# A change to a kernel

A Trainium2 kernel in raw Bass. Each change is traced through the code before it is run; then its result is given, and at the end why.

## The inputs

From the reference program:

~~~python
kernel_name = 'mk_seq_preln_d1_jaxref_r8_aaf74a'
_drawn_inputs = setup_inputs
def setup_inputs(seed: int=0):
    np.random.seed(seed)
    _w = jnp.asarray
    def _L0_attn_setup():
        import jax, jax.numpy as jnp
        import numpy as np
        import math
        N_HEADS, D_HEAD, D_MODEL = (16, 64, 128)
        B, S = (4, 256)
        NEG_MASK = -100000.0
        key = jax.random.key(seed)
        ks = jax.random.split(key, 9)
        bound = math.sqrt(6.0 / (D_MODEL + D_HEAD))
        def w(k):
            return jax.random.uniform(k, (N_HEADS, D_MODEL, D_HEAD), jnp.float32, -bound, bound)
        return {'x': jax.random.normal(ks[0], (B, S, D_MODEL), jnp.float32), 'Q_w': w(ks[1]), 'Q_b': jnp.zeros((N_HEADS, D_HEAD), jnp.float32), 'K_w': w(ks[2]), 'K_b': jnp.zeros((N_HEADS, D_HEAD), jnp.float32), 'V_w': w(ks[3]), 'V_b': jnp.zeros((N_HEADS, D_HEAD), jnp.float32), 'O_w': jax.random.uniform(ks[4], (N_HEADS, D_HEAD, D_MODEL), jnp.float32, -bound, bound), 'O_b': jnp.zeros((D_MODEL,), jnp.float32)}
    _L0_attn_in = _L0_attn_setup()
    def _L0_ffn_setup():
        import jax, jax.numpy as jnp
        import numpy as np
        E = 8
        H = 128
        D = 128
        TOP_K = 2
        key = jax.random.key(seed)
        k0, k1, k2, k3 = jax.random.split(key, 4)
        x = jax.random.normal(k0, (1, 256, H), dtype=jnp.float32)
        router_w = jax.random.normal(k1, (E, H), dtype=jnp.float32) * (1.0 / np.sqrt(H))
        up_proj = jax.random.normal(k2, (E, H, 2 * D), dtype=jnp.float32) * (1.0 / np.sqrt(H))
        down_proj = jax.random.normal(k3, (E, D, H), dtype=jnp.float32) * (1.0 / np.sqrt(D))
        return {'x': x, 'router_w': router_w, 'up_proj': up_proj, 'down_proj': down_proj}
    _L0_ffn_in = _L0_ffn_setup()
    _d = {'L0_attn_x': _L0_attn_in['x'], 'L0_attn_Q_w': _L0_attn_in['Q_w'], 'L0_attn_Q_b': _L0_attn_in['Q_b'], 'L0_attn_K_w': _L0_attn_in['K_w'], 'L0_attn_K_b': _L0_attn_in['K_b'], 'L0_attn_V_w': _L0_attn_in['V_w'], 'L0_attn_V_b': _L0_attn_in['V_b'], 'L0_attn_O_w': _L0_attn_in['O_w'], 'L0_attn_O_b': _L0_attn_in['O_b'], 'L0_ffn_router_w': _L0_ffn_in['router_w'], 'L0_ffn_up_proj': _L0_ffn_in['up_proj'], 'L0_ffn_down_proj': _L0_ffn_in['down_proj']}
    _x0 = _d['L0_attn_x']
    _d['L0_attn_x'] = jax.random.normal(jax.random.fold_in(jax.random.key(seed), 1), (4, 512, 128), dtype=_x0.dtype)
    del _x0
    return _d
def setup_inputs(seed=0):
    import zlib
    import numpy as np
    out = dict(_drawn_inputs(seed))
    spreads = {'L0_attn_Q_b': (0.0, 0.1),
     'L0_attn_K_b': (0.0, 0.1),
     'L0_attn_V_b': (0.0, 0.1),
     'L0_attn_O_b': (0.0, 0.1)}
    factors = {}
    for name, (base, spread) in spreads.items():
        noise = np.random.default_rng([zlib.crc32(name.encode()), seed]).standard_normal(out[name].shape)
        drawn = base * np.exp(spread * noise) if base else spread * noise
        out[name] = jnp.asarray(drawn.astype(out[name].dtype))
    for name, factor in factors.items():
        out[name] = (out[name] * factor).astype(out[name].dtype)
    return out
~~~

## The kernel

This version passes the check below. Parts that the changes do not touch are left out, as marked.

~~~python
from contextlib import ExitStack
import concourse.bass as bass
from concourse import mybir
F32 = mybir.dt.float32
F16 = mybir.dt.float16
BF16 = mybir.dt.bfloat16
ALU = mybir.AluOpType
ACT = mybir.ActivationFunctionType
AX_X = mybir.AxisListType.X
P = 128
WS = 16.0
EPS = 1e-5
NEG = -1e30
def build(nc, x, Q_w, Q_b, K_w, K_b, V_w, V_b, O_w, O_b, router_w, up_proj, down_proj, out):
    B, S, D = x.shape
    H, _, DH = Q_w.shape
    E, _, D2 = up_proj.shape
    assert D == P and 2 * DH == P and S == 4 * P and D2 == 2 * P and B == 4
    QT = S // P
    TILES = B * QT
    PAIRS = H // 2
    STEPS = PAIRS * B
    SC = WS * WS * DH ** 0.5
    VW = DH + 1
    VAL, MAX, ROW, EXP, ATT, STORE = 2, 2, 3, 4, 5, 6
    x_t = x.rearrange("b (t p) d -> p (b t) d", p=P)
    out_t = out.rearrange("b (t p) d -> p (b t) d", p=P)
    with ExitStack() as ctx:
        def sem(name):
            return ctx.enter_context(nc.semaphore(name))
# ... lines 31 to 55 left out
        identf = f32(cut(P), P)
# ... lines 57 to 61 left out
        mv = f32(cut(TILES * 2), TILES, 2)
        rstd = f32(cut(TILES), TILES)
        xTh = f16(cut(TILES * P // 2), TILES * P)
        xTl = f16(cut(TILES * P // 2), TILES * P)
        wqh, wql, wkh, wkl, wvh, wvl = (f16(cut(H * DH // 2), PAIRS, P) for _ in range(6))
        Vh = f16(cut(4 * QT * 2 * VW // 2), 4, QT, 2, VW)
        Vl = f16(cut(4 * QT * 2 * DH // 2), 4, QT, 2, DH)
        later_at = cut(8192)
        at_at = cut(PAIRS * TILES * P)
        ATh = f16(at_at, PAIRS, B, S)
        ATl = f16(at_at + PAIRS * TILES * P // 2, PAIRS, B, S)
        stack_at = cut(4 * 2 * 4 * S // 2)
        KLO, KHI, QHL, QSH = range(4)
# ... lines 75 to 78 left out
        P32 = f32(p32_at, 4, S)
        ph_at = cut(2 * 2 * 5 * S // 2)
        Ph = f16(ph_at, 2, 5, S)
        Pl = f16(ph_at + 2 * 5 * S // 2, 2, 5, S)
# ... lines 83 to 88 left out
        An = f32(cut(S), QT, P)
        xraw = f32(at_at, TILES, P)
        wraw = [f32(at_at + TILES * P + i * H * DH, PAIRS, P) for i in range(3)]
        xn = f32(at_at + TILES * P + 3 * H * DH, TILES, P)
        small = f32(at_at + 2 * TILES * P + 3 * H * DH, P)
        raw2 = f32(later_at, 4 * 1024)
        oraw = raw2[:, 0:PAIRS * P]
        upraw = raw2[:, 1024:1024 + E * D2]
        dnraw = raw2[:, 3072:3072 + E * P]
        w2_at = later_at + 4096
# ... lines 99 to 104 stand in the diff
        obb = f32(stack_at + 2048, P)
        sil = f32(p32_at, 2, S)
        h32 = f32(p32_at + 2 * S, 2, S)
        hh = f16(ph_at, 4, S)
        hl = f16(ph_at + 4 * S // 2, 4, S)
        gl_at = ph_at + 4 * S
        G = [f32(gl_at + i * TILES * E, TILES, E) for i in range(8)]
        g1 = [f32(gl_at + 8 * TILES * E + i * TILES, TILES) for i in range(4)]
        assert gl_at + 8 * TILES * E + 4 * TILES < at[0] and stack_at + 2 * TILES * P + P <= src_at
        OUT_BANK = [0, 4, 0, 4]
        ROUT_BANK = [5, 4]
        X2_BANK = [2, 3, 6, 7]
        XT_BANK = [6, 7, 2, 3]
        bank = [ctx.enter_context(nc.psum_tensor(f"bank{i}", [P, 512], F32)) for i in range(8)]
        proj_b = bank[0:2]
        st_b = bank[2:4]
        sn_b = bank[4:6]
        o_b = bank[6:8]
        x_in = [sem(f"x_in{b}") for b in range(B)]
        w_in = [sem(f"w_in{i}") for i in range(3)]
        small_in = sem("small_in")
        ident_done, const_done = sem("ident_done"), sem("const_done")
        stat_done, ln_done = sem("stat_done"), sem("ln_done")
        sd_done, rs_done = sem("sd_done"), sem("rs_done")
        xt_mm, xh_done, xl_done = sem("xt_mm"), sem("xh_done"), sem("xl_done")
        cols_mm, cols_done = sem("cols_mm"), sem("cols_done")
        wh_done, wl_done = sem("wh_done"), sem("wl_done")
        v_mm, vh_done, vl_done = sem("v_mm"), sem("vh_done"), sem("vl_done")
        qkbias_done, vbias_done = sem("qkbias_done"), sem("vbias_done")
        proj_mm, hi_done, lo_done = sem("proj_mm"), sem("hi_done"), sem("lo_done")
        dup_done = [sem("dup_done0"), sem("dup_done1")]
# ... lines 136 to 146 stand in the diff
        stat2_done, sd2_done, rs2_done, ln2_done = sem("stat2_done"), sem("sd2_done"), sem("rs2_done"), sem("ln2_done")
        x2t_mm, x2h_done, x2l_done = sem("x2t_mm"), sem("x2h_done"), sem("x2l_done")
        rout_mm, chain, gexp_in, gexp_done, gate_done = (
            sem("rout_mm"), sem("chain"), sem("gexp_in"), sem("gexp_done"), sem("gate_done"))
        up_mm, sil_done, h_done, hh_done, hl_done = (
            sem("up_mm"), sem("sil_done"), sem("h_done"), sem("hh_done"), sem("hl_done"))
        dn_mm, acc_done, out_done = sem("dn_mm"), sem("acc_done"), sem("out_done")
        def count(n, per, plus):
            k, c = n
            return k * (B * per) + (per * c + plus)
        def halfcount(n, per, plus):
            k, c = n
            return k * (B // 2 * per) + (per * (c // 2) + plus)
        def wait(eng, s, value):
            if not isinstance(value, int) or value > 0:
                eng.wait_ge(s, value)
        def live(n):
            k, c = n
# ... lines 165 to 170 stand in the diff
        def pipeline(eng, step, between=None):
            for c in range(STORE):
                if between:
                    between(c)
                step((0, c))
            with eng.Fori(1, PAIRS - 1) as k:
                for c in range(STORE - B, STORE):
                    step((k, c))
            for c in range(STORE - B, STORE + B):
                if between:
                    between(B * (PAIRS - 1) + c)
                step((PAIRS - 1, c))
        def pipeline_moe(eng, step, lag, between=None):
            for c in range(B):
# ... lines 185 to 187 left out
            with eng.Fori(1, E) as e:
                for c in range(B):
                    step((e, c))
            for c in range(lag):
                step((E, c))
        SN = [[(0, 3, 0)], [(0, 2, 0), (0, 0, 384)], [(1, 3, 0)], [(1, 2, 0), (1, 0, 384)], [(0, 1, 0), (1, 1, 256)]]
        SN_CUM = [1, 3, 4, 6, 8]
        ST = [[(0, 0, 0)], [(0, 1, 0), (0, 3, 384)], [(1, 0, 0)], [(1, 1, 0), (1, 3, 384)], [(0, 2, 0), (1, 2, 256)]]
        PH_ACT = [0, 1, 2, 4]
        def ph_wait(eng, n, u):
            if u in PH_ACT:
                eng.wait_ge(pha_done, count(n, len(PH_ACT), PH_ACT.index(u) + 1))
# ... lines 200 to 205 stand in the diff
                    if h == head and key_tile == j:
                        a = first + (i - j) * P
                        return tile[:, n[1] % 2, u, a:a + P]
        block = ctx.enter_context(nc.Block())
        @block.sync
        def _(sp):
            def load_x(b):
                sp.dma_start(xraw[:, QT * b:QT * b + QT, :], x_t[:, QT * b:QT * b + QT, :]).then_inc(x_in[b], 16)
# ... lines 214 to 227 left out
            def step(s):
                m = minus(s, ROW)
                if live(m):
                    sp.wait_ge(mrow_done, count(m, 1, 1))
                    sp.dma_start(stack[DH:DH + 1, m[1] % 4, QSH, :, :].rearrange("p h (t q) -> p (h t) q", t=QT),
                                 mrow[0:8, m[1] % 2, :]).then_inc(shift_in[m[1] % 2], 16)
                if live(s):
                    r, p = s[1] % 4, s[1] % 2
                    if isinstance(s[0], int):
                        sp.wait_ge(lo_done, count(s, 2, 2))
                    wait(sp, st_mm, count(s, 5, -15))
                    for h in range(2):
                        own = slice(DH * h, DH * h + DH)
                        sp.dma_start(stack[0:DH, r, 0:3, h, :], halves[own, p, 0:3, :]).then_inc(dup_done[p], 16)
# ... lines 242 to 257 stand in the diff
                if c == STEPS + 2:
                    sp.wait_ge(st_mm, 5 * (STEPS - 2))
                    sp.dma_start(obb[:, :], O_b.rearrange("(a m) -> a m", a=1).broadcast_to([P, D])).then_inc(x2_in, 16)
            sp.wait_ge(const_done, 1)
            pipeline(sp, step, prepare)
            for b in range(B):
                sp.wait_ge(acc_done, 4 * B * (E - 1) + 4 * (b + 1))
                sp.dma_start(out_t[:, QT * b:QT * b + QT, :], x1[:, QT * b:QT * b + QT, :]).then_inc(out_done, 16)
            sp.wait_ge(out_done, 16 * B)
        @block.gpsimd
        def _(pool):
# ... lines 269 to 271 left out
            g.memset(identf, 0.0).then_inc(ident_done, 1)
            pool.wait_ge(ident_done, 2)
            g.affine_select(out=identf, in_=identf, compare_op=ALU.not_equal, fill=1.0, base=0,
# ... lines 275 to 278 left out
            g.affine_select(out=mask[:, S - P:S], in_=mask[:, S - P:S], compare_op=ALU.is_ge, fill=NEG, base=0,
# ... lines 280 to 288 left out
                g.memset(stack[DH:DH + 1, :, KLO, h, :], SC).then_inc(ident_done, 1)
            pool.wait_ge(ident_done, 10)
            g.memset(dummy[:, 1:2], 0.0).then_inc(const_done, 1)
            pool.wait_ge(const_done, 1)
            pool.wait_ge(wvs_done, 1)
# ... lines 294 to 304 stand in the diff
                    g.tensor_tensor(Pl[:, n[1] % 2, u, :], P32[:, (5 * n[1] + u) % 4, :], Ph[:, n[1] % 2, u, :],
                                    ALU.subtract).then_inc(pl_done, 1)
                if live(m):
                    slot = (5 * m[1] + w) % 4
                    if len(ST[w]) == 1:
                        v, pattern = P32[:, slot, 0:P], [[1, P]]
                    else:
                        a = ST[w][1][2] // P
                        v = P32[:, slot, :].rearrange("p (a q) -> p a q", q=P)[:, 0:a + 1:a, :]
                        pattern = [[0, 2], [1, P]]
                    g.affine_select(out=v, in_=v, compare_op=ALU.is_ge, fill=0.0, base=0, pattern=pattern,
                                    channel_multiplier=-1).then_inc(tri_done, 1)
            def step(s):
                m, n = minus(s, EXP), minus(s, EXP + 1)
# ... lines 319 to 323 left out
            def moe(n):
                if live(n):
                    pool.wait_ge(hh_done, count(n, 1, 1))
                    wait(pool, dn_mm, count(n, 1, -3))
                    g.tensor_tensor(hl[:, n[1] % 4, :], h32[:, n[1] % 2, :], hh[:, n[1] % 4, :],
                                    ALU.subtract).then_inc(hl_done, 1)
            for c in range(B):
                moe((0, c))
            with pool.Fori(1, E) as e:
                for c in range(B):
                    moe((e, c))
        @block.scalar
        def _(act):
# ... lines 337 to 339 left out
            def weights_high(i):
                src = wraw[i].rearrange("p a n -> p (a n)")
                act.wait_ge(w_in[i], 16)
                a.activation((wqh, wkh, wvh)[i].rearrange("p a n -> p (a n)"), src,
                             ACT.Identity, scale=WS).then_inc(wh_done, 1)
                if i == 2:
                    a.activation(src, src, ACT.Identity, scale=WS).then_inc(wvs_done, 1)
            def normalise(b, src, dst, ready, done):
                act.wait_ge(ready, 2 * (b + 1))
                for t in range(QT * b, QT * b + QT):
                    a.activation(dst[:, t, :], src[:, t, :], ACT.Identity, bias=mv[:, t, 0:1],
                                 scale=rstd[:, t:t + 1]).then_inc(done, 1)
            def root(b, ready, done):
                act.wait_ge(ready, 9 * (b + 1))
                a.activation(rstd[:, QT * b:QT * b + QT], rstd[:, QT * b:QT * b + QT], ACT.Sqrt).then_inc(done, 1)
            def x_high(b):
                act.wait_ge(xt_mm, b + 1)
                a.activation(xTh[:, S * b:S * b + S], bank[XT_BANK[b]][:, :], ACT.Identity).then_inc(xh_done, 1)
# ... lines 358 to 362 left out
            a.activation(cols.rearrange("p a n -> p (a n)"), bank[4][:, 0:32], ACT.Identity, scale=WS).then_inc(cols_done, 1)
            act.wait_ge(cols_done, 2)
            a.activation(routh, cols[:, 3, :], ACT.Identity).then_inc(cols_done, 1)
# ... lines 366 to 368 left out
            def prepare(c):
# ... lines 370 to 373 left out
                    normalise(2, xraw, xn, rs_done, ln_done)
                if c == 2:
                    x_high(2)
                    root(3, stat_done, sd_done)
# ... lines 378 to 400 stand in the diff
                if u == PH_ACT[0]:
                    wait(act, av_mm, count(m, 2, -2))
                act.wait_ge(tri_done, count(m, 5, u + 1))
                a.activation(Ph[:, m[1] % 2, u, :], P32[:, idx % 4, :], ACT.Identity).then_inc(pha_done, 1)
            def step(s):
                v, w, m, n, t = (minus(s, d) for d in (VAL, ROW, EXP, EXP + 1, STORE))
                if live(w):
                    act.wait_ge(mt_mm, count(w, 1, 1))
                    wait(act, shift_in[w[1] % 2], halfcount(w, 16, 0))
                    a.activation(mrow[0:8, w[1] % 2, :], sn_b[(5 * w[1] + 4) % 2][0:8, 0:P],
                                 ACT.Identity).then_inc(mrow_done, 1)
# ... lines 412 to 421 left out
                if live(v):
                    act.wait_ge(v_mm, count(v, 1, 1))
                    wait(act, av_mm, count(v, 2, -6))
                    a.activation(Vh[:, v[1] % 4, :, :, 0:DH],
                                 proj_b[0][:, :].rearrange("p (t h d) -> p t h d", t=QT, h=2),
                                 ACT.Identity).then_inc(vh_done, 1)
# ... lines 428 to 436 left out
                if live(t):
                    a.activation(ATh[:, k, b, :], proj_b[1][:, :], ACT.Identity,
# ... lines 439 to 444 left out
            def halves_high(s, i):
                r = s[1] % 2
                if s[1] % B == 0 and i == 0:
                    act.wait_ge(qkbias_done, where(s)[0] + 1)
                act.wait_ge(proj_mm, count(s, 2, i + 1))
                if i == 0:
                    wait(act, dup_done[r], halfcount(s, 96, 0))
                a.activation(halves[:, r, (2, 1)[i], :], proj_b[i][:, :], ACT.Identity,
# ... lines 453 to 455 left out
            def x2_high(b):
                act.wait_ge(x2t_mm, b + 1)
                a.activation(xTh[:, S * b:S * b + S], bank[X2_BANK[b]][:, :], ACT.Identity).then_inc(x2h_done, 1)
            def gate_exp(i):
# ... lines 460 to 471 stand in the diff
                    x2_high(B - 1)
                    gate_exp(1)
            def silu(n):
                act.wait_ge(up_mm, count(n, 2, 1))
                wait(act, h_done, count(n, 1, -1))
                a.activation(sil[:, n[1] % 2, :], bank[n[1] % 2][:, :], ACT.Silu, scale=1.0 / WS).then_inc(sil_done, 1)
            def hhigh(n):
                act.wait_ge(h_done, count(n, 1, 1))
                wait(act, dn_mm, count(n, 1, -3))
                a.activation(hh[:, n[1] % 4, :], h32[:, n[1] % 2, :], ACT.Identity).then_inc(hh_done, 1)
            def moe(n):
                if live(n):
                    silu(n)
                m = minus(n, 1)
# ... lines 486 to 489 left out
        def _(dve):
# ... lines 491 to 496 left out
            def statistics(b, src, done):
                for t in range(QT * b, QT * b + QT):
                    v.bn_stats(stats[:, t, :], src[:, t, :]).then_inc(done, 1)
                dve.wait_ge(done, 9 * b + QT)
                for t in range(QT * b, QT * b + QT):
                    v.bn_aggr(mv[:, t, :], stats[:, t, :]).then_inc(done, 1)
                dve.wait_ge(done, 9 * b + 2 * QT)
                v.tensor_scalar(rstd[:, QT * b:QT * b + QT], mv[:, QT * b:QT * b + QT, 1], EPS, None,
                                ALU.add).then_inc(done, 1)
            def inverse(b, root_done, done):
                tiles = slice(QT * b, QT * b + QT)
# ... lines 508 to 510 left out
                v.scalar_tensor_tensor(mv[:, tiles, 0], mv[:, tiles, 0], -1.0, rstd[:, tiles],
                                       ALU.mult, ALU.mult).then_inc(done, 1)
# ... lines 513 to 516 left out
            def x_low(b):
                dve.wait_ge(xh_done, b + 1)
                v.tensor_tensor(xTl[:, S * b:S * b + S], bank[XT_BANK[b]][:, :], xTh[:, S * b:S * b + S],
                                ALU.subtract).then_inc(xl_done, 1)
            def weights_low(i):
                hi, lo = ((wqh, wql), (wkh, wkl))[i]
                dve.wait_ge(wh_done, 1 + i)
                v.scalar_tensor_tensor(lo.rearrange("p a n -> p (a n)"), wraw[i].rearrange("p a n -> p (a n)"), WS,
                                       hi.rearrange("p a n -> p (a n)"), ALU.mult, ALU.subtract).then_inc(wl_done, 1)
# ... lines 526 to 531 left out
            v.tensor_tensor(routl, cols[:, 3, :], routh, ALU.subtract).then_inc(cols_done, 1)
            def prepare(c):
                if c == 1:
                    x_low(1)
                    layernorm(2)
                if c == 2:
                    x_low(2)
# ... lines 539 to 560 stand in the diff
                if b == 0:
                    dve.wait_ge(xob_done, 1)
                v.scalar_tensor_tensor(x1[:, tiles, :], bank[OUT_BANK[b]][:, :].rearrange("p (t d) -> p t d", t=QT),
                                       1.0 / (WS * WS), xres[:, tiles, :], ALU.mult, ALU.add).then_inc(x1_done, 1)
                dve.wait_ge(x1_done, b + 1)
                statistics(b, x1, stat2_done)
            def maxima(m, g):
                r = m[1] % 2
                if g == 0:
                    wait(dve, mt_mm, count(m, 1, -1))
                dve.wait_ge(sn_mm, count(m, 5, g + 1))
                idx = 5 * m[1] + g
                wait(dve, max_done, count(m, 8, ([0] + SN_CUM)[g]))
                v.memset(dummy[:, 3:4], 0.0)
                for h, i, first in SN[g]:
                    n = P * (i + 1)
                    v.tensor_tensor_reduce(junk[:, idx % 2, first:first + n], sn_b[idx % 2][:, first:first + n],
                                           mask[:, S - n:S], -1.0 / SC, 3e38, ALU.add, ALU.min,
                                           mneg[:, r, QT * h + i:QT * h + i + 1]).then_inc(max_done, 1)
            def high(m, u):
                dve.wait_ge(tri_done, count(m, 5, u + 1))
                if u == min(set(range(5)) - set(PH_ACT)):
                    wait(dve, av_mm, count(m, 2, -2))
                v.tensor_copy(Ph[:, m[1] % 2, u, :], P32[:, (5 * m[1] + u) % 4, :]).then_inc(phd_done, 1)
            def halves_low(s, i):
                hi, lo = ((2, 3), (1, 0))[i]
                r = s[1] % 2
                if i == 0:
                    wait(dve, dup_done[r], halfcount(s, 96, 0))
                dve.wait_ge(hi_done, count(s, 2, i + 1))
# ... lines 591 to 597 stand in the diff
                    k, b = where(t)
                    if b == 0:
                        wait(dve, ath_done, count(t, 1, 0))
                        wait(dve, atl_done, count(t, 1, 0))
                        v.tensor_scalar(bias[:, 2:3], cols[:, 2, bass.ds(k, 1)], 1.0, None,
                                        ALU.mult).then_inc(vbias_done, 1)
                    for h in range(2):
                        v.reciprocal(rec[:, QT * h:QT * h + QT],
                                     o_b[h][:, 0:QT * VW].rearrange("p (t c) -> p t c", t=QT)[:, :, DH]).then_inc(rec_done, 1)
                    dve.wait_ge(rec_done, count(t, 2, 2))
                    wait(dve, at_mm, count(t, 1, 0))
                    for h in range(2):
                        v.tensor_tensor(An[:, :, DH * h:DH * h + DH],
                                        o_b[h][:, 0:QT * VW].rearrange("p (t c) -> p t c", t=QT)[:, :, 0:DH],
                                        rec[:, QT * h:QT * h + QT].unsqueeze(2).broadcast_to([P, QT, DH]),
# ... lines 613 to 618 stand in the diff
                    v.tensor_scalar(bias[:, 0:2], cols[:, 0:2, bass.ds(k, 1)].rearrange("p a n -> p (a n)"),
                                    1.0, None, ALU.mult).then_inc(qkbias_done, 1)
                    dve.wait_ge(qkbias_done, k + 1)
                if live(w):
                    maxima(w, 0)
# ... lines 624 to 631 left out
                if live(vv):
                    dve.wait_ge(vh_done, count(vv, 1, 1))
                    v.tensor_tensor(Vl[:, vv[1] % 4, :, :, :],
                                    proj_b[0][:, :].rearrange("p (t h d) -> p t h d", t=QT, h=2),
                                    Vh[:, vv[1] % 4, :, :, 0:DH], ALU.subtract).then_inc(vl_done, 1)
                if live(w):
                    maxima(w, 3)
                if live(t):
# ... lines 640 to 645 stand in the diff
                return where(n)[0]
            dve.wait_ge(const_done, 1)
            pipeline(dve, step, prepare)
            def x2_low(b):
                dve.wait_ge(x2h_done, b + 1)
                v.tensor_tensor(xTl[:, S * b:S * b + S], bank[X2_BANK[b]][:, :], xTh[:, S * b:S * b + S],
                                ALU.subtract).then_inc(x2l_done, 1)
            def gates(i):
                n = TILES // 2
                tiles = slice(n * i, n * i + n)
                logit, shifted, ex, first, cand, second, rest, order = (t[:, tiles, :] for t in G)
                top, top2, best, total = (t[:, tiles] for t in g1)
                logit = bank[ROUT_BANK[i]][:, 0:E * n].rearrange("p (t e) -> p t e", e=E)
                def over_e(t):
                    return t.unsqueeze(2).broadcast_to([P, n, E])
                dve.wait_ge(rout_mm, n * (i + 1))
                link(v.tensor_reduce(top, logit, AX_X, ALU.max))
                v.tensor_tensor(shifted, logit, over_e(top), ALU.subtract).then_inc(gexp_in, 1)
                dve.wait_ge(gexp_in, i + 1)
                link(v.scalar_tensor_tensor(cand, shifted, 0.0, order, ALU.is_ge, ALU.mult))
                link(v.tensor_reduce(best, cand, AX_X, ALU.max))
                link(v.tensor_tensor(first, cand, over_e(best), ALU.is_ge))
                link(v.scalar_tensor_tensor(rest, first, NEG, shifted, ALU.mult, ALU.add))
                link(v.tensor_reduce(top2, rest, AX_X, ALU.max))
                link(v.tensor_tensor(cand, rest, over_e(top2), ALU.is_ge))
                link(v.tensor_tensor(cand, cand, order, ALU.mult))
                link(v.tensor_reduce(best, cand, AX_X, ALU.max))
                link(v.tensor_tensor(second, cand, over_e(best), ALU.is_ge))
                link(v.tensor_tensor(first, first, second, ALU.add))
                dve.wait_ge(gexp_done, i + 1)
                link(v.tensor_tensor(ex, ex, first, ALU.mult))
                link(v.tensor_reduce(total, ex, AX_X, ALU.add))
                link(v.reciprocal(total, total))
                v.scalar_tensor_tensor(G[0][:, tiles, :], ex, 1.0 / (WS * WS), over_e(total),
                                       ALU.mult, ALU.mult).then_inc(gate_done, 1)
# ... lines 681 to 692 stand in the diff
                if c == 2:
                    x2_low(B - 1)
                    gates(1)
                    dve.wait_ge(gate_done, 2)
            def moe(n):
                if live(n):
                    dve.wait_ge(up_mm, count(n, 2, 2))
                    wait(dve, hl_done, count(n, 1, -1))
                    dve.wait_ge(sil_done, count(n, 1, 1))
                    v.tensor_tensor(h32[:, n[1] % 2, :], bank[2 + n[1] % 2][:, :], sil[:, n[1] % 2, :],
                                    ALU.mult).then_inc(h_done, 1)
                m = minus(n, 2)
                if live(m):
                    e, b = where(m)
                    dve.wait_ge(dn_mm, count(m, 1, 1))
                    wait(dve, acc_done, count(m, 4, -8))
                    for t in range(QT):
                        tile = QT * b + t
                        v.scalar_tensor_tensor(x1[:, tile, :], bank[6 + m[1] % 2][:, P * t:P * t + P],
                                               G[0][:, tile, bass.ds(e, 1)], x1[:, tile, :],
                                               ALU.mult, ALU.add).then_inc(acc_done, 1)
            pipeline_moe(dve, moe, 2, prepare2)
        @block.tensor
        def _(pe):
            def three(dst, ah, al, bh, bl, first=True, last=True):
                pe.matmul(dst, ah, bh, start=first, stop=False)
                pe.matmul(dst, ah, bl, start=False, stop=False)
                return pe.matmul(dst, al, bh, start=False, stop=last)
            def x_transposed(b):
                pe.wait_ge(ln_done, QT * (b + 1))
                for t in range(QT):
                    mm = pe.transpose(bank[XT_BANK[b]][:, P * t:P * t + P], xn[:, QT * b + t, :], identf)
                mm.then_inc(xt_mm, 1)
            pe.wait_ge(ident_done, 3)
            x_transposed(0)
            pe.wait_ge(small_in, 64)
            pe.transpose(bank[4][:, 0:32], small[0:32, :], identf[0:32, 0:32]).then_inc(cols_mm, 1)
            def prepare(c):
                if c == 2:
# ... lines 732 to 743 stand in the diff
                    tok = slice(P * t, P * t + P)
                    mm = three(bank[OUT_BANK[b]][:, P * t:P * t + P], ATh[:, c, b, tok], ATl[:, c, b, tok],
                               oh[:, c, :], ol[:, c, :], first=(c == 0), last=(c == PAIRS - 1))
                mm.then_inc(o_mm, 1)
            def project(s, i):
                k, b = where(s)
                if i == 0:
                    wait(pe, vl_done, count(s, 1, -VAL))
                else:
                    wait(pe, atl_done, count(s, 1, -STORE))
                if i == 0:
                    wait(pe, lo_done, count(s, 2, -1))
                else:
                    wait(pe, lo_done, count(s, 2, 0))
                if isinstance(s[0], int) and s[0] == 0:
                    pe.wait_ge(xl_done, b + 1)
                    pe.wait_ge(wl_done, i + 1)
                rows = slice(S * b, S * b + S)
                wh, wl = ((wqh, wql), (wkh, wkl))[i]
                three(proj_b[i][:, :], wh[:, k, :], wl[:, k, :], xTh[:, rows], xTl[:, rows]).then_inc(proj_mm, 1)
            def values(v):
                k, b = where(v)
                s = (v[0], v[1] + VAL)
                pe.wait_ge(lo_done, count(s, 2, 1) if live(s) else 2 * STEPS)
                wait(pe, vl_done, count(v, 1, 0))
                if isinstance(v[0], int) and v[0] == 0:
                    pe.wait_ge(wvl_done, 1)
                for t in range(QT):
                    tok = slice(S * b + P * t, S * b + P * t + P)
                    mm = three(proj_b[0][:, P * t:P * t + P], xTh[:, tok], xTl[:, tok], wvh[:, k, :], wvl[:, k, :])
                mm.then_inc(v_mm, 1)
            def scores_t(m, u):
# ... lines 776 to 778 left out
                wait(pe, exp_done, count(m, 5, u - 1))
                for h, j, first in ST[u]:
                    keys, rows = slice(P * j, P * j + P), slice(P * j, S)
                    dst = st_b[idx % 2][:, first:first + S - P * j]
                    st = stack[:, r, :, h]
                    pe.matmul(dst, st[:, KHI, keys], st[:, QHL, rows], start=True, stop=False)
                    mm = pe.matmul(dst, st[:, KLO, keys], st[:, QSH, rows], start=False, stop=True)
                mm.then_inc(st_mm, 1)
            def scores_n(m, g):
# ... lines 788 to 790 left out
                if g == 1:
                    wait(pe, mrow_done, count(m, 1, 0))
                wait(pe, max_done, count(m, 8, ([-2, 0] + SN_CUM)[g]))
                for h, i, first in SN[g]:
                    st = stack[:, r, :, h]
                    mm = pe.matmul(sn_b[idx % 2][:, first:first + P * (i + 1)], st[:, QHL, P * i:P * i + P],
# ... lines 797 to 803 stand in the diff
                    dst = o_b[h][:, VW * i:VW * i + VW]
                    for j in range(i + 1):
                        vh, vl = Vh[:, m[1] % 4, j, h, :], Vl[:, m[1] % 4, j, h, :]
                        ph, pl = p_block(Ph, m, h, j, i), p_block(Pl, m, h, j, i)
                        pe.matmul(dst, ph, vh, start=(j == 0), stop=False)
                        pe.matmul(dst[:, 0:DH], ph, vl, start=False, stop=False)
                        mm = pe.matmul(dst, pl, vh, start=False, stop=(j == i))
                mm.then_inc(av_mm, 1)
            def step(s):
                v, w, x, m, a, t = (minus(s, d) for d in (VAL, MAX, ROW, EXP, ATT, STORE))
# ... lines 814 to 817 left out
                if live(x):
                    pe.wait_ge(max_done, count(x, 8, 8))
                    pe.transpose(sn_b[(5 * x[1] + 4) % 2][0:8, 0:P], mneg[:, x[1] % 2, :], identf).then_inc(mt_mm, 1)
# ... lines 821 to 835 left out
                if live(t):
                    pe.wait_ge(norm_done, count(t, 2, 2))
                    wait(pe, lo_done, count(s, 2, 2) if live(s) else 2 * STEPS)
                    wait(pe, atl_done, count(t, 1, 0))
                    for q in range(QT):
# ... lines 841 to 846 stand in the diff
                    scores_t(m, 3)
                if live(a):
                    attend(a, 0)
                if live(w):
                    scores_n(w, 4)
                if live(a):
                    attend(a, 1)
                project_out(s, 2)
                if live(m):
# ... lines 856 to 866 stand in the diff
                    pe.wait_ge(x1_done, B)
                for t in range(QT * b, QT * b + QT):
# ... lines 869 to 890 stand in the diff
            def up(n):
                e, b = where(n)
                rows = slice(S * b, S * b + S)
                if isinstance(e, int) and e == 0:
                    pe.wait_ge(x2l_done, b + 1)
                wait(pe, h_done, count(n, 1, -1))
                for i in range(2):
                    cs = slice(P * i, P * i + P)
                    three(bank[2 * i + n[1] % 2][:, :], uph[:, e, cs], upl[:, e, cs],
                          xTh[:, rows], xTl[:, rows]).then_inc(up_mm, 1)
            def down(m):
                e, b = where(m)
                pe.wait_ge(hl_done, count(m, 1, 1))
                wait(pe, acc_done, count(m, 4, -4))
                for t in range(QT):
                    tok = slice(P * t, P * t + P)
                    mm = three(bank[6 + m[1] % 2][:, tok], hh[:, m[1] % 4, tok], hl[:, m[1] % 4, tok],
                               dnh[:, e, :], dnl[:, e, :])
                mm.then_inc(dn_mm, 1)
            def moe(n):
                if live(n):
                    up(n)
# ... lines 913 to 919 stand in the diff
_OUTS = [((4, 512, 128), 'float32')]
def kernel(**inputs):
    import numpy as _np
    import concourse.bacc as _bacc
# ... lines 924 to 938 left out
~~~

## The check

Each version is built for the chip and then run in the instruction-level simulator with its race detector on. The run must end, and the outputs must be finite and agree with the reference within bounds. A version can fail by a data race, a semaphore race, a deadlock, NaN or inf, wrong values, a read of memory that it has not written, or a refusal by the build. The simulator fills memory that was never written with NaN and refuses most reads of bytes that still belong to an earlier tile.

## Change 1, to the kernel above

~~~diff
--- before.py
+++ after.py
@@ -99,6 +99,8 @@
         oh, ol = (f16(w2_at + i * 512, PAIRS, P) for i in range(2))
         uph, upl = (f16(w2_at + 1024 + i * 1024, E, D2) for i in range(2))
         dnh, dnl = (f16(w2_at + 3072 + i * 512, E, P) for i in range(2))
+        LATER = [(oraw, oh, ol), (upraw[:, 0:1024], uph[:, 0:E // 2, :], upl[:, 0:E // 2, :]),
+                 (upraw[:, 1024:2048], uph[:, E // 2:E, :], upl[:, E // 2:E, :]), (dnraw, dnh, dnl)]
         x1 = f32(stack_at + 2048 + P, TILES, P)
         xn2 = f32(src_at, TILES, P)
         xres = f32(stack_at, TILES, P)
@@ -136,11 +138,12 @@
         shift_in = [sem("shift_in0"), sem("shift_in1")]
         sn_mm, max_done, mt_mm, mrow_done = sem("sn_mm"), sem("max_done"), sem("mt_mm"), sem("mrow_done")
         st_mm, exp_done, tri_done = sem("st_mm"), sem("exp_done"), sem("tri_done")
-        pha_done, phd_done, pl_done = sem("pha_done"), sem("phd_done"), sem("pl_done")
+        pha_done, phd_done, pl_done, pld_done = sem("pha_done"), sem("phd_done"), sem("pl_done"), sem("pld_done")
         av_mm, rec_done, norm_done = sem("av_mm"), sem("rec_done"), sem("norm_done")
         at_mm, ath_done, atl_done = sem("at_mm"), sem("ath_done"), sem("atl_done")
-        x2_in, w2_in = sem("x2_in"), [sem(f"w2_in{i}") for i in range(3)]
-        w2h_done, w2l_done = sem("w2h_done"), sem("w2l_done")
+        x2_in, w2_in = sem("x2_in"), [sem(f"w2_in{i}") for i in range(4)]
+        w2h_done, w2s_done = sem("w2h_done"), sem("w2s_done")
+        w2lp_done, w2ld_done = sem("w2lp_done"), sem("w2ld_done")
         xob_done = sem("xob_done")
         wvs_done, wvl_done = sem("wvs_done"), sem("wvl_done")
         o_mm, x1_done = sem("o_mm"), sem("x1_done")
@@ -165,6 +168,9 @@
             return not isinstance(k, int) or 0 <= B * k + c < STEPS
         def minus(n, d):
             return (n[0], n[1] - d)
+        def prev(n):
+            k, c = minus(n, 1)
+            return (k + c // B, c % B) if isinstance(k, int) else (k, c)
         def where(n):
             k, c = n
             return k + c // B, c % B
@@ -200,6 +206,18 @@
             else:
                 rest = [w for w in range(5) if w not in PH_ACT]
                 eng.wait_ge(phd_done, count(n, len(rest), rest.index(u) + 1))
+        SHARED = STEPS - B
+        PL_DVE = [1, 3]
+        PL_POOL = [0, 2, 4]
+        def shared(n):
+            return isinstance(n[0], int) and B * n[0] + n[1] >= SHARED
+        def low_wait(eng, n, u):
+            if not shared(n):
+                wait(eng, pl_done, count(n, 5, u + 1))
+            elif u in PL_DVE:
+                eng.wait_ge(pld_done, len(PL_DVE) * (B * n[0] + n[1] - SHARED) + PL_DVE.index(u) + 1)
+            else:
+                eng.wait_ge(pl_done, 5 * SHARED + len(PL_POOL) * (B * n[0] + n[1] - SHARED) + PL_POOL.index(u) + 1)
         def p_block(tile, n, head, j, i):
             for u, parts in enumerate(ST):
                 for h, key_tile, first in parts:
@@ -242,16 +260,16 @@
                         sp.dma_start(stack[0:DH, r, QSH, h, :], halves[own, p, 2, :]).then_inc(dup_done[p], 16)
                         sp.dma_start(stack[DH:P, r, 1:3, h, :], halves[own, p, 1:4:2, :]).then_inc(dup_done[p], 16)
             def prepare(c):
-                if c == 2:
+                half = slice(E // 2 * (c - 2), E // 2 * (c - 1))
+                if c == 1:
                     sp.dma_start(oraw.rearrange("p (a m) -> p a m", a=PAIRS),
                                  O_w.rearrange("(a h) d m -> (h d) a m", h=2)).then_inc(w2_in[0], 16)
-                if c in (4, 5):
-                    half = slice(E // 2 * (c - 4), E // 2 * (c - 3))
+                if c in (2, 3):
                     sp.dma_start(upraw.rearrange("p (e n) -> p e n", e=E)[:, half, :],
-                                 up_proj[half].rearrange("e h n -> h e n")).then_inc(w2_in[1], 16)
-                if c == STEPS:
+                                 up_proj[half].rearrange("e h n -> h e n")).then_inc(w2_in[c - 1], 16)
+                if c == 4:
                     sp.dma_start(dnraw.rearrange("p (e n) -> p e n", e=E),
-                                 down_proj.rearrange("e h n -> h e n")).then_inc(w2_in[2], 16)
+                                 down_proj.rearrange("e h n -> h e n")).then_inc(w2_in[3], 16)
                 if c == STEPS + 1:
                     sp.wait_ge(st_mm, 5 * (STEPS - 3))
                     sp.dma_start(xres[:, :, :], x_t).then_inc(x2_in, 16)
@@ -294,11 +312,18 @@
             pool.wait_ge(wh_done, 3)
             g.tensor_tensor(wvl.rearrange("p a n -> p (a n)"), wraw[2].rearrange("p a n -> p (a n)"),
                             wvh.rearrange("p a n -> p (a n)"), ALU.subtract).then_inc(wvl_done, 1)
+            def later_low(i):
+                raw, hi, lo = LATER[i]
+                pool.wait_ge(w2s_done, i + 1)
+                g.tensor_tensor(lo.rearrange("p a n -> p (a n)"), raw, hi.rearrange("p a n -> p (a n)"),
+                                ALU.subtract).then_inc(w2lp_done, 1)
+            later_low(0)
+            later_low(1)
             def low_then_tri(lo, mask_of):
                 (n, u), (m, w) = lo, mask_of
                 if live(m):
                     pool.wait_ge(exp_done, count(m, 5, w + 1))
-                if live(n):
+                if live(n) and not (shared(n) and u in PL_DVE):
                     if u == 0:
                         wait(pool, av_mm, count(n, 2, -2))
                     ph_wait(pool, n, u)
@@ -378,23 +403,28 @@
                     normalise(3, xraw, xn, rs_done, ln_done)
                 if c == 3:
                     x_high(3)
+                    later_high(0)
+                if c == 4:
+                    later_high(1)
                 if c == 5:
-                    later_high(0)
-                if c == STEPS + 2:
-                    later_high(1)
-                if c == STEPS + 3:
                     later_high(2)
+                    later_high(3)
                 if c == STEPS + 5:
                     root(0, stat2_done, sd2_done)
                     normalise(0, x1, xn2, rs2_done, ln2_done)
             def later_high(i):
-                raw, dst = ((oraw, oh), (upraw, uph), (dnraw, dnh))[i]
-                act.wait_ge(w2_in[i], (16, 32, 16)[i])
+                raw, dst, _ = LATER[i]
+                act.wait_ge(w2_in[i], 16)
                 a.activation(dst.rearrange("p a n -> p (a n)"), raw, ACT.Identity, scale=WS).then_inc(w2h_done, 1)
+                if i < 2:
+                    a.activation(raw, raw, ACT.Identity, scale=WS).then_inc(w2s_done, 1)
             def expo(m, u):
                 idx = 5 * m[1] + u
                 act.wait_ge(st_mm, count(m, 5, u + 1))
-                wait(act, pl_done, count(m, 5, u - 3))
+                if u == 4:
+                    low_wait(act, m, 0)
+                elif live(minus(m, 1)):
+                    low_wait(act, prev(m), u + 1)
                 a.activation(P32[:, idx % 4, :], st_b[idx % 2][:, :], ACT.Exp, scale=1.0 / SC).then_inc(exp_done, 1)
             def high(m, u):
                 idx = 5 * m[1] + u
@@ -460,12 +490,10 @@
                 tiles = slice(TILES // 2 * i, TILES // 2 * i + TILES // 2)
                 act.wait_ge(gexp_in, i + 1)
                 a.activation(G[2][:, tiles, :], G[1][:, tiles, :], ACT.Exp, scale=1.0 / WS).then_inc(gexp_done, 1)
-            x2_high(0)
             for b in range(1, B):
                 root(b, stat2_done, sd2_done)
                 normalise(b, x1, xn2, rs2_done, ln2_done)
-                if b < B - 1:
-                    x2_high(b)
+                x2_high(b - 1)
             gate_exp(0)
             def prepare2(c):
                 if c == 2:
@@ -539,22 +567,30 @@
                     layernorm(3)
                 if c == 3:
                     x_low(3)
-                if c == 5:
-                    later_low(0)
-                if c == STEPS + 2:
-                    later_low(1)
-                if c == STEPS + 3:
-                    later_low(2)
-                    dve.wait_ge(x2_in, 32)
-                    v.tensor_tensor(xres, xres, obb.unsqueeze(1).broadcast_to([P, TILES, P]), ALU.add).then_inc(xob_done, 1)
                 if c == STEPS + 5:
                     residual(0)
                     inverse(0, sd2_done, rs2_done)
             def later_low(i):
-                raw, hi, lo = ((oraw, oh, ol), (upraw, uph, upl), (dnraw, dnh, dnl))[i]
+                raw, hi, lo = LATER[i]
                 dve.wait_ge(w2h_done, i + 1)
                 v.scalar_tensor_tensor(lo.rearrange("p a n -> p (a n)"), raw, WS, hi.rearrange("p a n -> p (a n)"),
-                                       ALU.mult, ALU.subtract).then_inc(w2l_done, 1)
+                                       ALU.mult, ALU.subtract).then_inc(w2ld_done, 1)
+            def fill(s):
+                c = B * s[0] + s[1] if isinstance(s[0], int) else 0
+                if c == STEPS + 2:
+                    later_low(2)
+                if c == STEPS + 3:
+                    later_low(3)
+                if c == STEPS + 4:
+                    dve.wait_ge(x2_in, 32)
+                    v.tensor_tensor(xres, xres, obb.unsqueeze(1).broadcast_to([P, TILES, P]), ALU.add).then_inc(xob_done, 1)
+                if c == STEPS + 5:
+                    residual(1)
+            def low(n, u):
+                if u in PH_ACT:
+                    ph_wait(dve, n, u)
+                v.tensor_tensor(Pl[:, n[1] % 2, u, :], P32[:, (5 * n[1] + u) % 4, :], Ph[:, n[1] % 2, u, :],
+                                ALU.subtract).then_inc(pld_done, 1)
             def residual(b):
                 tiles = slice(QT * b, QT * b + QT)
                 dve.wait_ge(o_mm, QT * (b + 1))
@@ -591,7 +627,7 @@
                 v.scalar_tensor_tensor(halves[:, r, lo, :], proj_b[i][:, :], bias[:, i:i + 1],
                                        halves[:, r, hi, :], ALU.add, ALU.subtract).then_inc(lo_done, 1)
             def step(s):
-                vv, w, n, t = minus(s, VAL), minus(s, MAX), minus(s, EXP + 1), minus(s, STORE)
+                vv, w, m, n, t = (minus(s, d) for d in (VAL, MAX, EXP, EXP + 1, STORE))
                 if live(t):
                     dve.wait_ge(av_mm, count(t, 2, 2))
                     wait(dve, norm_done, count(t, 2, 0))
@@ -613,6 +649,10 @@
                                         ALU.mult).then_inc(norm_done, 1)
                 if live(n):
                     high(n, 3)
+                    if shared(n):
+                        dve.wait_ge(phd_done, count(n, 1, 1))
+                        low(n, 3)
+                fill(s)
                 if live(s) and s[1] % B == 0:
                     k, _ = where(s)
                     wait(dve, lo_done, count(s, 2, 0))
@@ -640,6 +680,8 @@
                     dve.wait_ge(ath_done, count(t, 1, 1))
                     v.scalar_tensor_tensor(ATl[:, k0(t), t[1] % B, :], proj_b[1][:, :], bias[:, 2:3],
                                            ATh[:, k0(t), t[1] % B, :], ALU.add, ALU.subtract).then_inc(atl_done, 1)
+                if live(m) and shared(m):
+                    low(m, 1)
                 if live(w):
                     maxima(w, 4)
             def k0(n):
@@ -681,12 +723,11 @@
             for e in range(E):
                 v.memset(G[7][:, :, e], float(E - e)).then_inc(chain, 1)
             links[0] += E
-            x2_low(0)
             for b in range(1, B):
-                residual(b)
                 inverse(b, sd2_done, rs2_done)
+                x2_low(b - 1)
                 if b < B - 1:
-                    x2_low(b)
+                    residual(b + 1)
             dve.wait_ge(chain, links[0])
             gates(0)
             def prepare2(c):
@@ -732,12 +773,17 @@
                     pe.wait_ge(cols_done, 2)
                 if c in (1, 2, 3):
                     x_transposed(c)
+            def x2_transposed(b):
+                pe.wait_ge(ln2_done, QT * (b + 1))
+                for t in range(QT):
+                    mm = pe.transpose(bank[X2_BANK[b]][:, P * t:P * t + P], xn2[:, QT * b + t, :], identf)
+                mm.then_inc(x2t_mm, 1)
             def project_out(s, t):
                 if not isinstance(s[0], int) or B * s[0] + s[1] < STEPS + STORE - B + 1:
                     return
                 b = B * s[0] + s[1] - (STEPS + STORE - B + 1)
                 if t == 0:
-                    pe.wait_ge(w2l_done, 1)
+                    pe.wait_ge(w2lp_done, 1)
                     pe.wait_ge(atl_done, STEPS - B + b + 1)
                     wait(pe, x1_done, b - 1)
                 for c in range(PAIRS):
@@ -797,7 +843,8 @@
                                    st[:, KHI, 0:P * (i + 1)], start=True, stop=True)
                 mm.then_inc(sn_mm, 1)
             def attend(m, h):
-                pe.wait_ge(pl_done, count(m, 5, 5))
+                for u in (PL_DVE[-1:] if shared(m) else []) + [4]:
+                    low_wait(pe, m, u)
                 pe.wait_ge(vl_done, count(m, 1, 1))
                 wait(pe, norm_done, count(m, 2, 0))
                 for i in range(QT):
@@ -841,6 +888,9 @@
                         mm = pe.transpose(proj_b[1][:, P * q:P * q + P], An[:, q, :], identf)
                     mm.then_inc(at_mm, 1)
                 project_out(s, 1)
+                if isinstance(s[0], int) and B * s[0] + s[1] == STEPS + 5:
+                    pe.wait_ge(exp_done, 5 * STEPS)
+                    x2_transposed(0)
                 if live(w):
                     scores_n(w, 3)
                 if live(m):
@@ -856,11 +906,6 @@
                     scores_t(m, 4)
                 project_out(s, 3)
             pipeline(pe, step, prepare)
-            def x2_transposed(b):
-                pe.wait_ge(ln2_done, QT * (b + 1))
-                for t in range(QT):
-                    mm = pe.transpose(bank[X2_BANK[b]][:, P * t:P * t + P], xn2[:, QT * b + t, :], identf)
-                mm.then_inc(x2t_mm, 1)
             def router(b):
                 pe.wait_ge(x2l_done, b + 1)
                 if b == B // 2:
@@ -869,22 +914,22 @@
                     tok = slice(P * t, P * t + P)
                     a = E * (t % (TILES // 2))
                     three(bank[ROUT_BANK[b // 2]][:, a:a + E], xTh[:, tok], xTl[:, tok], routh, routl).then_inc(rout_mm, 1)
-            pe.wait_ge(mrow_done, STEPS)
-            pe.wait_ge(exp_done, 5 * STEPS)
-            x2_transposed(0)
             last = (PAIRS - 1, STORE + B)
             project_out(last, 0)
+            pe.wait_ge(mrow_done, STEPS)
+            router(0)
             project_out(last, 1)
             x2_transposed(1)
-            router(0)
             project_out(last, 2)
             project_out(last, 3)
-            x2_transposed(2)
-            router(1)
             def prepare2(c):
+                if c == 0:
+                    pe.wait_ge(w2lp_done, 2)
                 if c == 1:
+                    x2_transposed(2)
+                    router(1)
+                if c == 2:
                     router(2)
-                if c == 2:
                     x2_transposed(B - 1)
                 if c == 3:
                     router(B - 1)
@@ -913,7 +958,7 @@
                 m = minus(n, 2)
                 if live(m):
                     down(m)
-            pe.wait_ge(w2l_done, 3)
+            pe.wait_ge(w2ld_done, 2)
             pipeline_moe(pe, moe, 2, prepare2)
 _INS = ['L0_attn_x', 'L0_attn_Q_w', 'L0_attn_Q_b', 'L0_attn_K_w', 'L0_attn_K_b', 'L0_attn_V_w', 'L0_attn_V_b',
         'L0_attn_O_w', 'L0_attn_O_b', 'L0_ffn_router_w', 'L0_ffn_up_proj', 'L0_ffn_down_proj']
~~~

### Trace

1. The diff, in order.
- `LATER`: four (raw, hi, lo) triples over `raw2` and the w2 area.
- Semaphores: `pld_done`, `w2s_done`, `w2lp_done` and `w2ld_done` are new; `w2_in` has four entries; `w2l_done` is gone.
- `prev`, `shared`, `low_wait`: the Pl subtraction is split between Pool and DVE for the last four steps.
- sync: the later weights load at c = 1..4.
- gpsimd: `later_low(0)` and `later_low(1)`; `low_then_tri` skips u in (1, 3) when shared.
- scalar: `later_high` moves to c = 3..5; `expo` waits differ; `x2_high(b - 1)` follows `normalise(b)`.
- vector: `fill`, `low`; `residual(1)` moves into step 37; the later loop becomes inverse, x2_low(b-1), residual(b+1).
- tensor: `x2_transposed(0)` moves into step 37 (bank 2); `router(0)`, `x2_transposed(2)` and `router(1)` move, the last two into `prepare2(1)`; `attend` waits change.

2. Do the later loads hit live bytes? `later_at = cut(8192)` is its own region: raw takes words 0..4095 and w2 takes 4096..8191. `upraw[:, 0:1024]` is E/2*D2 = 4*256 = 1024 words, matching `uph[:, 0:E // 2, :]`. Each DMA has its own semaphore, so `act.wait_ge(w2_in[i], 16)` covers exactly one DMA. That closes it.

3. Does Pool deadlock before its pipeline? It waits for `w2s_done` 2, which Activation gives in `prepare(4)`, before step 4. The first `expo` is for m = s-4 = 0 at s = 4, so nothing earlier on Activation needs the Pool triangle. Sync issues `w2_in[1]` at its `prepare(2)`, after step 1 with `lo_done` 4, which Activation and DVE have supplied by then. No cycle.

4. Is `hi` complete when Pool passes `w2s_done`? Activation writes `hi`, then scales raw in place and increments. The Trainium skill's PSUM page states that the ScalarE queue is strict FIFO and that engine-attached increments fire on completion, so the later increment follows the earlier instruction. Pieces 2 and 3 stay unscaled, and DVE applies WS to them itself. Scaling is right in both forms.

5. The shared counts. STEPS = 8*4 = 32, SHARED = 28. The Fori covers k = 1..6 and s up to 29, so n reaches only 24; shared steps fall in the unrolled tail with integer k. For n = 28, Pool gives 140+1, +2, +3 for u = 0, 2, 4; DVE gives `pld_done` 1 for u = 1 and 2 for u = 3. For n = 31 the totals are 152 and 8. The DVE order is low(m,1) at the end of step m+4, then low(n,3) at the start of step m+5, which matches the indices.

6. P32 reuse: idx-4 is (m,0) for u = 4 and (m-1,u+1) otherwise, as `expo` now states. `prev((7,-2))` gives (6,1) = 25, correct. Symbolic k gives 5m+u-3, the old value.

7. Is DVE's write of Pl ordered after the older attend? low(m,1) waits on `pha_done` for u = 1; Activation waited on `av_mm` at u = 0 first. low(n,3) follows `high`, which has `wait(dve, av_mm, count(m, 2, -2))` at u = 3. Closed. Whether Activation's high(m,1) comes early enough for DVE's low(m,1) rests on lines 439 to 444, which are left out.

8. `fill`: s = 34 and 35 do the low parts, needing `w2h_done` 3 and 4 from c = 5. s = 36 adds obb after `x2_in` 32, before `residual(0)` at prepare 37. `residual(1)` at s = 37 needs `o_mm` 8, reached when PE ends step 36 (b = s-35 = 1). Satisfied.

9. PE at step 37: `x2_transposed(0)` writes bank 2 after `exp_done` 160, so st_b[0] is read out. It needs `ln2_done` 4, which follows residual(0) in DVE's prepare 37. No cycle.

10. After the pipeline, DVE runs, for b = 1: inverse(1), x2_low(0), residual(2); for b = 2: inverse(2), x2_low(1), residual(3). PE runs project_out(last,0), router(0), project_out(last,1), x2_transposed(1), project_out(last,2), project_out(last,3), then the MoE pipeline. `OUT_BANK = [0, 4, 0, 4]`, so residual(2) reads bank 0, filled by project_out of b = 2 in step 37.

11. Which banks does the first MoE step write? `up((0,0))` writes `bank[2 * i + n[1] % 2]`, banks 0 and 2. Bank 2 was read by x2_high(0) and x2_low(0), and `pe.wait_ge(x2l_done, b + 1)` with b = 0 covers those. Bank 0 is read by residual(2), which DVE issues after x2_low(0).

12. Does anything order residual(2) before up((0,0))? List PE's waits after the step pipeline up to there, besides `w2lp_done` 1 and `atl_done` 32 in project_out(last,0), both from before residual(2):
- `x1_done` 2 in project_out(last,0): residuals 0 and 1 only.
- `mrow_done` 32: unrelated.
- `x2l_done` 1 in router(0): x2_low(0), one position before residual(2).
- `ln2_done` 8 in x2_transposed(1): Activation's normalise(1), which needs `rs2_done` 4 from inverse(1), earlier still.
- `w2ld_done` 2 and `w2lp_done` 2: finished long before.
- `wait(pe, h_done, count(n, 1, -1))` has value -1 and is dropped.

None reaches `x1_done` 3 or anything after it.

13. The removed order: the old text ran `x2_transposed(2)` before the pipeline. Its `ln2_done` 12 comes after normalise(2), hence after residual(2)'s read of bank 0. The new text puts it in `prepare2` under c == 1. The lines of `pipeline_moe` that call `between` are left out, but `prepare2(0)` contains only `w2lp_done`, so whether `between` precedes or follows the step, up((0,0)) has no such wait.

14. Could the data path force it? residual(2) waits only for `o_mm` 12, so it often runs while PE is in project_out(last,1..3). That is timing, not an edge. The read is VectorE on bank 0 and the write is TensorE on bank 0, all partitions. The Trainium skill's PSUM page says two engines on one bank and quadrant must be guarded by semaphore.

15. Other new places: up((0,1)) writes banks 1 and 3 behind `x2l_done` 2, and bank 1's last reader is behind `atl_done` 32. `router(2)` writes bank 4 behind `x1_done` B. Both hold.

16. Weighing: the arithmetic, counts and buffers hold. The one fault is PE's up((0,0)) overwriting bank 0 with no order after DVE's residual(2) read. It is an absent edge on every schedule, so a race detector should report it. The forecast is a data race on PSUM bank 0; the remaining doubt is that the timing may separate the two accesses.

Verdict before the run: it fails with a data race (chance of passing: 12 in 100).

### Result

The version failed with a data race.

~~~text
PsumBankConflict: PSUM bank conflict (core 0): PE WRITE(bank0) and the earlier DVE READ(bank0) both use PSUM bank 0, partitions 0-31, and nothing orders them: the earlier instruction is DVE instruction #1072 and engine PE is only synchronized with DVE instructions through #1071.
Prior Instruction I-2273 : DVE TensorScalarPtr wait:S[o_mm]>=12 out=[dt.float32@arena_set+35528:[[53000, 128], [1, 512]]] in=[dt.float32@bank0_set:[[512, 128], [1, 512]], 0.00390625, dt.float32@arena_set+33352:[[53000, 128], [1, 512]]] op0=AluOpType.mult reverse0=False op1=AluOpType.add reverse1=False apply_transpose=False is_tensor_scalar_addr=False is_scalar_tensor_tensor=True is_tensor_tensor_scan=False negate_second_output=False  update:S[x1_done]++1
Current Instruction I-4893 :  PE Matmult wait:S[x2l_done]>=1 out=[dt.float32@bank0_set:[[512, 128], [1, 512]]] in=[dt.float16@arena_set+1136:[[106000, 128], [1, 512]], dt.float16@arena_set+25744:[[106000, 128], [1, 128]]] start_tensor_calc=True stop_tensor_calc=False tile_size=(128, 128) tile_position=(0, 0) 
~~~

## Trying a fix

Step 12 found it: PE write I-4893, `up((0,0))`, carries only `x2l_done` 1, while DVE #1072, I-2273, is `residual(2)` reading `bank0` after `o_mm` 12. PE is synchronized through #1071. It needs `x1_done` 3 before `pipeline_moe`, independent of left-out lines 185 to 187.

~~~diff
--- before.py
+++ after.py
@@ -960,4 +960,5 @@
                     down(m)
             pe.wait_ge(w2ld_done, 2)
+            pe.wait_ge(x1_done, 3)
             pipeline_moe(pe, moe, 2, prepare2)
 _INS = ['L0_attn_x', 'L0_attn_Q_w', 'L0_attn_Q_b', 'L0_attn_K_w', 'L0_attn_K_b', 'L0_attn_V_w', 'L0_attn_V_b',
~~~

The third `x1_done` increment completes `residual(2)`, so `up((0,0))` follows its read. That residual needs `o_mm` 12 and the x2 chain of batch 0, all supplied by PE before the wait, so no cycle appears. `residual(3)` on bank 4 is already guarded by `x1_done` 4 in `router(2)`; banks 6 and 7 by `x2l_done` 3 and 4. The fourth increment follows DVE's own wait for 3. The remaining risk is a later MoE fault hidden by the early stop. Chance of passing: 90 in 100.

The patched version passed the check.

The run confirms that `x1_done` 3 ahead of `pipeline_moe` closes the fault, with no deadlock and no later fault behind it; the patched version was not run on a chip. The third increment marks the end of the read of bank 0, not of all of `residual(2)`: its statistics run after that increment, and PE does not wait for them. The patch gives up only PE's freedom to start `up((0,0))` before that read finishes, which was the race itself; `x2_transposed(2)` and `router(1)` stay under `c == 1`.

## Why change 1 failed

The Trainium skill's PSUM page asks for a semaphore by bank and quadrant, not by address, wherever TensorE writes and VectorE reads. By that page the chip does not arbitrate: an overlap gives `PSUM_COLLISION` and wrong data. No run here shows whether the two accesses overlap on a chip. Before the change, the wait in `x2_transposed(2)`, ahead of the MoE pipeline, supplied this order indirectly.

The trace in hindsight. The forecast was right, and by the real cause. Step 12 decided it by listing PE's waits up to the write and placing the one that reaches furthest into DVE's queue, `x2l_done` 1, "one position before residual(2)". Step 13 holds too: it names the lost order and argues both readings of the left-out `between` call. Step 7 left one point to left-out lines 439 to 444, the timing of Activation's `high(m,1)`. The patched version differs by one PE wait and passed, which settles that doubt and the deadlock, count and P32 questions of steps 3, 5, 6 and 9 for the simulator. Step 14's "often runs while PE is in project_out(last,1..3)" is not shown by either run.

To carry over. When work that carries a wait is moved to a later place on its engine, list the waits left on that engine before its next write of each PSUM bank, and check that they cover the bank's last reader on every other engine, directly or through a chain of waits, not merely an instruction queued before that reader.
